# A change to a kernel

A Trainium2 kernel in raw Bass. Each change is traced through the code before it is run; then its result is given, and at the end why.

## The inputs

From the reference program:

~~~python
kernel_name = 'mk_flamingo_gated_d2_seqx_r4_da77c8'
~~~

The reference program's inputs, by name, type and shape:

~~~text
x: float32 [4, 512, 512]
fside_BxS2xS2_0: float32 [4, 512, 512]
ctx_1024: float32 [4, 512, 256]
fside_BxSx2_0: float32 [4, 512, 2]
g_xattn: float32 [2]
g_ffn: float32 [2]
L0_ffn_gate_w: float32 [8, 512]
L0_ffn_gate_b: float32 [8]
L0_ffn_W1: float32 [8, 256, 512]
L0_ffn_W2: float32 [8, 512, 256]
L0_ffn_W3: float32 [8, 256, 512]
L0_ffn_Ws1: float32 [256, 512]
L0_ffn_Ws2: float32 [512, 256]
L0_ffn_Ws3: float32 [256, 512]
L1_xattn_Wq: float32 [512, 512]
L1_xattn_Wkv: float32 [256, 1024]
L1_xattn_Wout: float32 [512, 512]
L1_xattn_bout: float32 [512]
L1_ffn_router_w: float32 [8, 512]
L1_ffn_w1: float32 [8, 512, 128]
L1_ffn_w2: float32 [8, 128, 512]
L1_ffn_w3: float32 [8, 512, 128]
~~~

## The kernel

This version passes the check below. Parts that the changes do not touch are left out, as marked.

~~~python
import math
from contextlib import ExitStack, contextmanager
import numpy as np
import concourse.bass as bass
from concourse import mybir
P = 128
F32 = mybir.dt.float32
BF16 = mybir.dt.bfloat16
F16 = mybir.dt.float16
I32 = mybir.dt.int32
U32 = mybir.dt.uint32
ALU = mybir.AluOpType
# ... lines 13 to 21 left out
class Chain:
    def __init__(self, eng, sem, base=0):
        self.eng, self.sem, self.base, self.n = eng, sem, base, 0
    def step(self, ins):
        ins.then_inc(self.sem, 1)
        self.n += 1
    def wait(self):
        self.eng.wait_ge(self.sem, self.base + self.n)
# ... lines 30 to 49 left out
def flamingo_gated_stack(nc, x, fside_sq, ctx, fside_pos, g_xattn, g_ffn, gate_w, gate_b, W1, W2, W3,
                         Ws1, Ws2, Ws3, Wq, Wkv, Wout, bout, router_w, w1, w2, w3, out):
    NB, S, D = x.shape
    TB = S // P
    NT = NB * TB
    DC = D // P
    with ExitStack() as top:
        X = top.enter_context(nc.sbuf_tensor("X", [P, NT, D], F32))
        identf = top.enter_context(nc.sbuf_tensor("identf", [P, P], F32))
# ... lines 59 to 61 left out
        PS = top.enter_context(nc.psum_tensor("PS", [P, 8, 512], F32))
# ... lines 63 to 66 left out
        before = top.enter_context(nc.sbuf_tensor("before", [P, P], BF16))
        ones_b = top.enter_context(nc.sbuf_tensor("ones_b", [P, P], BF16))
        l0_xattn(nc, X, PS, identf, identb, tg, ln_eps, before, ones_b, x, fside_sq, ctx, g_xattn, g_ffn, fside_pos, Wkv, tables, k_raw, v_dram)
        weights = top.enter_context(nc.sbuf_tensor("l0_weights", [P, 2, NT], F32))
        pos = top.enter_context(nc.sbuf_tensor("l0_pos", [P, 2, NT], I32))
        shared_w = top.enter_context(nc.sbuf_tensor("shared_w", [P, 3 * 2 * D], F32))
        xT_late = nc.dram_tensor("f0_xT", (NB // 2, P, DC, S), F32).ap()
        ys = nc.dram_tensor("f0_y", (l0_moe(NT, W1.shape[0], W1.shape[1]).tiles * P, D), F32).ap()
# ... lines 75 to 78 left out
def l0_xattn(nc, X, PS, identf, identb, tg, ln_eps, before, ones_b, x, fside_sq, ctx, g_xattn, g_ffn, fside_pos, Wkv,
             tables_dram, k_raw, v_dram):
    NB, S, D = x.shape
    TB, DC = S // P, D // P
    I0 = ctx.shape[2]
    IC = I0 // P
    with ExitStack() as s:
        def sb(name, shape, dt=F32):
            return s.enter_context(nc.sbuf_tensor(name, shape, dt))
        sem = s.enter_context(signals(nc, "l0_"))
# ... lines 89 to 125 left out
        xh = sb("xh", [P, TB, D])
        guw = sb("guw", [P, 4, D])
        dw = sb("dw", [P, 4, I0])
        stats = sb("stats", [P, NB * TB, 6])
        mv = sb("mv", [P, NB * TB, 2])
        sd = sb("sd", [P, NB * TB])
        rstd = sb("rstd", [P, NB * TB])
# ... lines 133 to 150 left out
        var_ready = sem("var_ready")
        sd_ready = sem("sd_ready")
# ... lines 153 to 163 left out
        def _(sp):
# ... lines 165 to 182 left out
        def _(pool):
# ... lines 184 to 196 left out
            for b in range(NB):
                side.pool_angles(pool, b)
                if b:
                    for t in range(TB):
                        pool.wait_ge(y_ready, (b - 1) * TB + t + 1)
                        rows = X[:, (b - 1) * TB + t, :]
# ... lines 203 to 206 left out
        def _(pe):
# ... lines 208 to 337 left out
        def _(act):
# ... lines 339 to 371 left out
            def silu(d):
                for t in range(TB):
                    act.wait_ge(hs_ready, d * TB + t + 1)
                    nc.scalar.activation(silu_g[:, t, :], hs[:, t, 0:I0], ACT.Silu).then_inc(silu_ready, 1)
            act.wait_ge(consts_ready, 5)
            def normalize(b):
# ... lines 378 to 439 left out
        def _(v):
# ... lines 441 to 458 left out
            def normalize(b):
# ... lines 460 to 464 left out
            def reduce_turned(L, b, part, bank):
                n = 2 * L.halves
                v.wait_ge(L.turned, n * b + part + 1)
                at = L.kc if part < L.halves else 0
# ... lines 469 to 533 left out
            def add_rows(b, t):
                v.wait_ge(y_ready, b * TB + t + 1)
                rows = X[:, b * TB + t, :]
# ... lines 537 to 604 left out
class Weights:
    FILLS, RING = 6, 4
    def __init__(self, nc, sb, sem, PS, identf, W13, W2, shared13, shared2, W1_d, W2_d, W3_d, Ws1, Ws2, Ws3):
        self.nc, self.PS, self.identf, self.W13, self.W2 = nc, PS, identf, W13, W2
        self.shared13, self.shared2 = shared13, shared2
        self.E, self.I, self.D = W1_d.shape
        self.IC, self.DC = self.I // P, self.D // P
# ... lines 612 to 616 left out
        rows = "(t p) d -> p t d"
# ... lines 618 to 653 left out
def moe_front(nc, X, PS, identf, ln_eps, moe, router_w, before, ones_b, gate_b, weights, pos,
              tile_set, token_of, xn_dram, W13, W2, shared_w, xT_late, tgate, raw):
    NB, TB = moe.NT // 4, 4
    D = X.shape[2]
    DC, E, I, IC = D // P, moe.E, moe.I, moe.IC
# ... lines 659 to 661 left out
    LATE = (2, 3)
    NS = moe.NT // 2
    with ExitStack() as s:
        def sb(name, shape, dt=F32):
            return s.enter_context(nc.sbuf_tensor(f"{moe.name}r_{name}", shape, dt))
        sem = s.enter_context(signals(nc, f"{moe.name}_"))
        xh = sb("xh", [P, TB, D])
        xT = [sb(f"xT{k}", [P, DC, TB * P]) for k in range(2)]
        stats = sb("stats", [P, TB, 6])
        mv = sb("mv", [P, TB, 2])
        sd = sb("sd", [P, TB])
        rstd = sb("rstd", [P, TB])
# ... lines 674 to 686 left out
        var_ready = sem("var_ready")
        sd_ready = sem("sd_ready")
        xh_ready = sem("xh_ready")
        x_turned = sem("x_turned")
        xT_ready = sem("xT_ready")
# ... lines 692 to 709 left out
        HT_ready, down_done, z_ready, added = sem("HT_ready"), sem("down_done"), sem("z_ready"), sem("added")
# ... lines 711 to 738 left out
        def _(sp):
# ... lines 740 to 744 left out
        def _(v):
# ... lines 746 to 788 left out
        def _(act):
# ... lines 790 to 847 left out
        def _(pool):
# ... lines 849 to 868 left out
        def _(pe):
# ... lines 870 to 905 left out
            def tile(j, beside, behind):
                rows, at = of_tile(j)
# ... lines 908 to 933 left out
        self.nc, self.bank, self.moe, self.before, self.ones_b, self.logits = nc, bank, moe, before, ones_b, logits
        self.gate_b_row, self.softmax_first, self.weights, self.pos = gate_b_row, softmax_first, weights, pos
# ... lines 936 to 944 left out
        self.first = sb("first", [P, NT])
# ... lines 946 to 994 left out
        last = [(k, t) for k in range(2) for t in range(self.moe.NT)][-1]
# ... lines 996 to 1100 left out
class KeyRotation:
# ... lines 1102 to 1105 left out
        self.NB, _, _, self.S = tables_dram.shape
        self.units = k_raw.shape[0]
        self.DC = self.units // self.NB
# ... lines 1109 to 1114 left out
        self.cut = sem("k_cut")
        self.parts_stored = [sem(f"k_parts_stored{k}") for k in range(2)]
        self.steps = sem("k_steps")
    def at(self, group, turn, lag):
        half = turn // 2 - lag
        batch, chunk = group + half // self.DC, half % self.DC
        number = batch * self.DC + chunk
        if isinstance(number, int) and not 0 <= number < self.units:
            return None
        return number, batch, chunk
# ... lines 1125 to 1129 left out
        unit = self.at(group, turn, 0)
# ... lines 1131 to 1135 left out
        unit = self.at(group, turn, self.LAG + 1)
# ... lines 1137 to 1144 left out
    def vector(self, v, group, turn):
        unit = self.at(group, turn, self.LAG)
        if not unit:
            return
        m, b, c = unit
        k, nv = c % 2, self.nc.vector
        raw, swapped, parts = self.raw[k][:], self.swapped[:], self.parts[k]
        ch = Chain(v, self.steps, m * self.STEPS)
        if turn % 2 == 0:
            if isinstance(m, int) and m == 0:
                v.wait_ge(self.tab_loaded, 16)
            v.wait_ge(self.raw_loaded[k], (m - k) * 8 + 16)
            v.nop(nofuse=True)
            ch.step(nv.stream_shuffle(swapped, raw, PAIR_SWAP))
            ch.wait()
            ch.step(nv.tensor_tensor(raw, raw, self.tab[:, bass.ds(b, 1), 0, :], ALU.mult))
            ch.step(nv.tensor_tensor(swapped, swapped, self.tab[:, bass.ds(b, 1), 1, :], ALU.mult))
            ch.wait()
            ch.step(nv.tensor_tensor(raw, raw, swapped, ALU.add))
        else:
            ch.n = 4
            ch.wait()
            if not (isinstance(m, int) and m < 2):
                v.wait_ge(self.parts_stored[k], (m - k) * 8)
            ch.step(nv.tensor_copy(parts[:, 0:1, :], raw))
            ch.wait()
            ch.step(nv.tensor_tensor(raw, raw, parts[:, 0:1, :], ALU.subtract))
            ch.wait()
            ch.step(nv.tensor_copy(parts[:, 1:2, :], raw))
            ch.wait()
            nv.tensor_tensor(parts[:, 2:3, :], raw, parts[:, 1:2, :], ALU.subtract).then_inc(self.cut, 1)
def expert_tiles(nc, PS, ident, moe, W13, W2, tile_set, token_of, xn_dram, y_dram, keys):
    I, IC, T, dt = moe.I, moe.IC, moe.tiles, moe.dt
    D = xn_dram.shape[1]
    DC = D // P
    U = UNROLL
    with ExitStack() as s:
        def sb(name, shape, dt=F32):
            return s.enter_context(nc.sbuf_tensor(f"{moe.name}_{name}", shape, dt))
        sem = s.enter_context(signals(nc, f"{moe.name}_"))
# ... lines 1185 to 1199 left out
        HT_ready = sem("HT_ready")
# ... lines 1201 to 1230 left out
        def _(pool):
# ... lines 1232 to 1242 left out
        def _(pe):
# ... lines 1244 to 1287 left out
        def _(act):
# ... lines 1289 to 1293 left out
            def silu(j, k):
                act.wait_ge(up_done, j + 1)
                if not (isinstance(j, int) and j < U):
                    act.wait_ge(h_ready, j - U + 1)
                nc.scalar.activation(SG[k][:], PS[:, 2 + k % 2, 0:I], ACT.Silu).then_inc(silu_ready, 1)
# ... lines 1299 to 1305 left out
        def _(v):
# ... lines 1307 to 1319 left out
        def _(sp):
# ... lines 1321 to 1328 left out
class Combine:
    def __init__(self, nc, sb, sem, X, dt, weights, pos, tgate, y_dram, ring, homes=()):
        self.nc, self.X, self.weights, self.pos, self.tgate, self.y_dram, self.ring = nc, X, weights, pos, tgate, y_dram, ring
        self.NT, D = X.shape[1], X.shape[2]
        homes = list(homes) + [sb(f"rows{n}", [P, D], dt)[:] for n in range(2 * ring - len(homes))]
        self.rows = [homes[2 * r:2 * r + 2] for r in range(ring)]
        self.tw = sb("tw", [P, 2, self.NT])
        self.tw_ready = sem("tw_ready")
        self.fetched = [sem(f"fetched{r}") for r in range(ring)]
        self.tile_added = sem("tile_added")
        self.steps = sem("combine_steps")
    def pool(self, pool, t):
        r = t % self.ring
        if t >= self.ring:
            pool.wait_ge(self.tile_added, t - self.ring + 1)
        for k in range(2):
            pool.indirect_dma_start(out=self.rows[r][k], out_offset=None, in_=self.y_dram,
                                    in_offset=bass.IndirectOffsetOnAxis(ap=self.pos[:, k, t:t + 1].bitcast(U32), axis=0),
                                    ).then_inc(self.fetched[r], 16)
    def vector_start(self, v):
        self.nc.vector.tensor_scalar(self.tw[:], self.weights[:], self.tgate, None, ALU.mult).then_inc(self.tw_ready, 1)
        v.wait_ge(self.tw_ready, 1)
    def vector(self, v, t):
        r, x = t % self.ring, self.X[:, t, :]
        ch = Chain(v, self.steps, t)
        v.wait_ge(self.fetched[r], 32 * (t // self.ring + 1))
        ch.step(self.nc.vector.scalar_tensor_tensor(x, self.rows[r][0], self.tw[:, 0, t:t + 1], x, ALU.mult, ALU.add))
        ch.wait()
        self.nc.vector.scalar_tensor_tensor(x, self.rows[r][1], self.tw[:, 1, t:t + 1], x, ALU.mult, ALU.add).then_inc(self.tile_added, 1)
def combine_and_store(nc, X, moe, weights, pos, tgate, y_dram, out):
    NT = moe.NT
    with ExitStack() as s:
        def sb(name, shape, dt=F32):
            return s.enter_context(nc.sbuf_tensor(f"{moe.name}c_{name}", shape, dt))
        sem = s.enter_context(signals(nc, f"{moe.name}c_"))
        rows = Combine(nc, sb, sem, X, moe.dt, weights, pos, tgate, y_dram, 4)
# ... lines 1365 to 1368 left out
        def _(sp):
# ... lines 1370 to 1374 left out
        def _(pool):
# ... lines 1376 to 1378 left out
        def _(v):
# ... lines 1380 to 1384 left out
def l0_ffn(nc, X, PS, identf, tg, ln_eps, before, ones_b, gate_w, gate_b, W1, W2, W3, Ws1, Ws2, Ws3,
           k_raw, tables_dram, k_parts, weights, pos, ys, shared_w, xT_late):
    E, I, D = W1.shape
    NT = X.shape[1]
    moe = l0_moe(NT, E, I)
    with ExitStack() as s:
        def sb(name, shape, dt=F32):
            return s.enter_context(nc.sbuf_tensor(f"f0_{name}", shape, dt))
# ... lines 1393 to 1400 left out
class SideJobs:
# ... lines 1402 to 1408 left out
    def __init__(self, nc, sb, sem, PS, identf, ctx, fside_pos, Wkv, tables_dram, k_raw, v_dram):
        self.nc, self.PS, self.bank, self.identf = nc, PS, PS[:, self.BANK, :], identf
        self.fside_pos, self.Wkv, self.tables_dram, self.k_raw, self.v_dram = fside_pos, Wkv, tables_dram, k_raw, v_dram
        self.NB, self.S, C = ctx.shape
        self.NPOS = fside_pos.shape[2]
        self.CC, self.TB, self.D = C // P, self.S // P, Wkv.shape[1] // 2
        self.DC, self.NH = self.D // P, self.D // HEAD
        S = self.S
# ... lines 1417 to 1420 left out
        self.pos = sb("pos", [self.NPOS, S])
# ... lines 1422 to 1461 left out
    def bank_of(self, i, job):
        n = self.jobs.index(job)
        return self.PS[:, self.SECOND[i] if i in self.SECOND and n % 2 else self.BANK, :]
# ... lines 1465 to 1474 left out
        for b, kind, n in [job for slot in (self.schedule[i][:4], self.schedule[i][4:])[half] for job in slot]:
# ... lines 1476 to 1499 left out
        for b, kind, n in self.schedule[i][slot]:
# ... lines 1501 to 1534 left out
        for b, kind, n in self.schedule[i][slot]:
# ... lines 1536 to 1572 left out
    def pool_angles(self, pool, b):
# ... lines 1574 to 1577 left out
        def do(ins):
            ch.step(ins)
            ch.wait()
# ... lines 1581 to 1609 left out
def rotate_and_cut(eng, ch, src, swapped, turned, tab, n, parts, ready):
# ... lines 1611 to 1614 left out
    ch.wait()
    ch.step(eng.tensor_tensor(turned, turned, swapped, ALU.add))
    ch.wait()
    eng.nop(nofuse=True)
    ch.step(eng.tensor_scalar(parts[0], turned, 1.0, 0.0, ALU.mult, ALU.add))
    ch.wait()
    ch.step(eng.tensor_tensor(turned, turned, parts[0], ALU.subtract))
    ch.wait()
    eng.nop(nofuse=True)
    ch.step(eng.tensor_scalar(parts[1], turned, 1.0, 0.0, ALU.mult, ALU.add))
# ... lines 1625 to 1631 stand in the diff
        self.N = len(self.DOWN)
        self.first = X.shape[1] - self.N
        self.DC = homes[0].shape[1]
        self.I = I = 2 * P
        self.IC = I // P
        self.W13, self.W2 = shared_weights(keep, I, X.shape[2])
# ... lines 1638 to 1657 stand in the diff
    def silu(self, act, n):
        act.wait_ge(self.up_done, n + 1)
        if n >= 2:
            act.wait_ge(self.gated, n - 1)
        self.nc.scalar.activation(self.SG[n % 2], self.bank(n)[:, 0:self.I], ACT.Silu).then_inc(self.silu_ready, 1)
# ... lines 1663 to 1672 left out
    def take(self, act, n):
# ... lines 1674 to 1676 left out
        self.nc.scalar.copy(self.HT[n % 2], self.bank(n)[:, 0:self.I]).then_inc(self.HT_ready, 1)
    def down(self, pe, n, c):
        if c == 0:
            pe.wait_ge(self.HT_ready, n + 1)
            in_front = [m for m in range(n) if self.DOWN[m] == self.DOWN[n]]
            if in_front:
                pe.wait_ge(self.added, in_front[-1] + 1)
        last = self.nc.tensor.matmul(self.PS[:, self.DOWN[n], :], self.HT[n % 2][:, c * P:(c + 1) * P], self.W2[:, c, :],
                                     start=(c == 0), stop=(c == self.IC - 1))
        if c == self.IC - 1:
            last.then_inc(self.down_done, 1)
    def add(self, v, n):
        v.wait_ge(self.down_done, n + 1)
        x = self.X[:, self.first + n, :]
        self.nc.vector.scalar_tensor_tensor(x, self.PS[:, self.DOWN[n], :], self.tgate, x, ALU.mult, ALU.add).then_inc(self.added, 1)
class LastStage:
    def __init__(self, nc, sem, X, PS, identf, identb, tg, ln_eps, ffn, early, xT, Q6, K6, tab, qf, swapped, parts):
        router_w, w1, w2, w3, out = ffn
        self.nc, self.X, self.PS, self.identf, self.identb, self.ln_eps = nc, X, PS, identf, identb, ln_eps
        self.router_w, self.w1, self.w2, self.w3 = router_w, w1, w2, w3
        self.E, self.D, self.I = E, D, I = w1.shape
        self.NT, self.DC, self.TB = NT, DC, TB = X.shape[1], D // P, 4
        self.NB, self.HE = NT // TB, E // 2
# ... lines 1700 to 1705 left out
        self.xT = xT
        self.xb = [Q6[0][:, k].rearrange("p h s -> p (h s)").rearrange("p (c n) -> p c n", c=DC) for k in range(2)]
        self.xh = [Z[:].rearrange("p o h s -> p (o h s)").bitcast(F32).rearrange("p (t d) -> p t d", t=TB) for Z in (Q6[1], K6[1])]
# ... lines 1709 to 1734 left out
        self.stats = piece([NT, 6])
        self.mv = piece([NT, 2])
        self.sd = piece([NT])
        self.rstd = piece([NT])
# ... lines 1739 to 1746 left out
        self.steps_norm, self.var_ready, self.sd_ready, self.xh_ready = f1("steps_norm"), f1("var_ready"), f1("sd_ready"), f1("xh_ready")
        self.x_turned, self.xT_ready, self.xb_ready = f1("x_turned"), f1("xT_ready"), f1("xb_ready")
# ... lines 1749 to 1787 left out
        TB, HE, I = self.TB, self.HE, self.I
# ... lines 1789 to 1827 left out
    def normalize(self, v, b):
# ... lines 1829 to 1836 left out
        nc, TB, E = self.nc, self.TB, self.E
# ... lines 1838 to 1858 left out
        nc, TB, E = self.nc, self.TB, self.E
# ... lines 1860 to 1872 left out
        nc, PS, TB, NB, NT = self.nc, self.PS, self.TB, self.NB, self.NT
# ... lines 1874 to 1918 left out
    def scalar_main(self, act):
        nc, PS, TB, NB, NT = self.nc, self.PS, self.TB, self.NB, self.NT
# ... lines 1921 to 1925 left out
        def silu(j, h):
            n = 2 * j + h
            act.wait_ge(self.up_done, n + 1)
            if j:
                act.wait_ge(self.hf_ready, n - 1)
            nc.scalar.activation(self.SG[h].rearrange("p e i -> p (e i)"), PS[:, 2 * h, :], ACT.Silu).then_inc(self.silu_ready, 1)
# ... lines 1932 to 1980 left out
        nc, PS, TB, DC, E, HE, NT = self.nc, self.PS, self.TB, self.DC, self.E, self.HE, self.NT
# ... lines 1982 to 2038 left out
def attention(nc, X, PS, identf, identb, ones_b, tg, ln_eps, tgate, Wq, Wout, bout, tables_dram, k_parts, v_dram, routed,
              late_work, ffn):
    NT, D = X.shape[1], X.shape[2]
    NB, TB, DC, S = NT // 4, 4, D // P, 512
# ... lines 2043 to 2046 left out
    FOUR = 4 * HEAD
    EVEN = [range(i * HEAD, (i + 1) * HEAD) for i in range(SLOTS)]
    ODD = [range(FOUR + i * HEAD, FOUR + (i + 1) * HEAD) for i in range(4)] + [range(i * HEAD, (i + 1) * HEAD) for i in range(2)]
    ROWS = (EVEN, ODD)
# ... lines 2051 to 2056 left out
    with ExitStack() as s:
        def sb(name, shape, dt=F32):
            return s.enter_context(nc.sbuf_tensor(f"a_{name}", shape, dt))
        sem = s.enter_context(signals(nc, "a_"))
        early = sb("early", [P, 2, DC, D])
        wq, xh = early[:, 0], early[:, 1]
# ... lines 2063 to 2070 left out
        xT = sb("xT", [P, DC, S])
        stats = sb("stats", [P, TB, 6])
        mv = sb("mv", [P, TB, 2])
        sd = sb("sd", [P, TB])
        rstd = sb("rstd", [P, TB])
# ... lines 2076 to 2082 left out
        OT = sb("OT", [P, S])
        rsum = sb("rsum", [P, TB, 4, 1])
# ... lines 2085 to 2091 stand in the diff
        tab_loaded = sem("tab_loaded")
        kv_loaded = [sem(f"kv_loaded{k}") for k in range(RING)]
# ... lines 2094 to 2097 left out
        var_ready, sd_ready, xh_ready, bias_added = sem("var_ready"), sem("sd_ready"), sem("xh_ready"), sem("bias_added")
        xT_ready = sem("xT_ready")
# ... lines 2100 to 2120 left out
        steps_norm, steps_rotate, steps_max, steps_out = sem("steps_norm"), sem("steps_rotate"), sem("steps_max"), sem("steps_out")
        late = LateTiles(nc, sem, X, PS, identf, late_work, E[1], (attnT[0][:], wo[:]))
        f1 = LastStage(nc, sem, X, PS, identf, identb, tg, ln_eps, ffn, early, xT, Q6, K6, tab[0], qf, swapped, parts)
# ... lines 2124 to 2134 left out
        def jobs(b, c, slot):
# ... lines 2136 to 2147 left out
            for d, when in enumerate((0, 0, 1, 2) if crowded else (0, 1, 2, 3)):
                add(when, "q", before(b, c, -3), d)
            add(3 if crowded else 4, "o", before(b, c, 1), 1)
# ... lines 2151 to 2157 stand in the diff
                add(when, "p", (b - 1, 0), (c, d))
            if (b, c) == (NB - 1, DC - 1):
# ... lines 2160 to 2163 left out
            return found
        def ups(n, parts=range(DC)):
# ... lines 2166 to 2178 stand in the diff
        def turns(eng, turn):
            for b in range(-1, NB):
                for c in range(DC):
                    turn(b, c)
            turn(NB, 0)
# ... lines 2184 to 2190 stand in the diff
        def n_ring(unit, per):
            return (unit[0] + 1) * per
        def max_heads(b, c):
            return [(before(b, c, -1), 4 + st) if st < 4 else (before(b, c, -2), st - 4) for st in range(8)]
        def n_max(unit, h, pair):
            b, c = unit
            return b * (DC * HU * 2) + c * HU * 2 + h * 2 + pair + 1
        def n_st(unit, step, h):
            b, c = unit
# ... lines 2200 to 2210 stand in the diff
            return 4 * unit[0] + unit[1] - n < 0
        ROTATE = 6
        def load_q(eng, unit, slots):
            k = unit[1]
            for i in slots:
                by_head = q_parts[bass.ds(unit[0] * DC + k, 1), Q_PART[i]].rearrange("a (h o d) s -> o d (a h) s", o=2, d=HEAD)
                for o in range(2):
                    at = ROWS[o][i]
                    eng.dma_start(Q6[k][at.start:at.stop, o], by_head[o]).then_inc(q_loaded[k], 16)
# ... lines 2220 to 2225 stand in the diff
                if not is_first(unit, RING):
                    sp.wait_ge(pv_done, n_unit(unit, 8) - RING * 8)
                for i, part in enumerate(K_PART):
                    by_head = k_parts[bass.ds(unit[0], 1), part, k * P:(k + 1) * P, :].rearrange("a (h o d) s -> o d (a h) s", o=2, d=HEAD)
                    for o in range(2):
                        at = ROWS[o][i]
                        sp.dma_start(K6[k][at.start:at.stop, o], by_head[o]).then_inc(kv_loaded[k], 16)
                sp.dma_start(V[k][:].rearrange("p t h d -> p (t h d)"), v_dram[bass.ds(unit[0], 1), k].rearrange("a p t n -> p (a t n)")).then_inc(kv_loaded[k], 16)
            def turn(b, c):
                unit = before(b, c, -3)
                if not is_unit(*unit):
                    return
                k = unit[1]
# ... lines 2239 to 2255 stand in the diff
                sp.wait_ge(parts_ready, n_unit(unit))
                u_q = q_parts[bass.ds(unit[0] * DC + k, 1)]
# ... lines 2258 to 2264 left out
        def _(pool):
# ... lines 2266 to 2312 left out
        def _(pe):
            B = PS[:, 7, :]
            def do(kind, unit, extra):
                b, c = unit
                if kind == "ex":
                    f1.turn_x(pe, b, extra)
                if kind == "el":
                    f1.router(pe, b)
                if kind == "es":
# ... lines 2322 to 2329 stand in the diff
                    if unit == (0, 0):
                        pe.wait_ge(wq_loaded, 16)
                    last = nc.tensor.matmul(B, wq[:, extra, c * P:(c + 1) * P], xT[:, extra, :], start=(extra == 0), stop=(extra == DC - 1))
                    if is_last_part(kind, extra):
# ... lines 2334 to 2340 left out
                if kind == "o":
                    pe.wait_ge(OT_ready, n_unit(unit, 2) - 1 + extra)
# ... lines 2343 to 2359 left out
            DONE = {"x": (xT_ready, lambda u, e: u[0] * DC + e + 1), "q": (qf_ready, lambda u, e: n_unit(u)),
                    "m": (mT_ready, lambda u, e: n_unit(u)), "o": (o_normed, lambda u, e: n_unit(u, 2) - 1 + e),
                    "a": (aT_ready, lambda u, e: n_unit(u)), "p": (x_added, lambda u, e: u[0] * TB + e[0] + 1),
                    "ex": (f1.xT_ready, lambda u, e: e + 1), "el": (f1.lT_ready, lambda u, e: 1), "es": (f1.logits_taken, lambda u, e: 1)}
            prior = [None]
            def turn(b, c):
# ... lines 2366 to 2372 stand in the diff
                        do(*job)
                        prior[0] = job
                    for kind, m, part in late_jobs(b, c, n):
                        if kind == "u":
                            late.up(pe, m, part)
                        if kind == "t":
                            late.turn(pe, m)
                        if kind == "d":
                            late.down(pe, m, part)
                def scores(unit, step, h):
# ... lines 2383 to 2387 left out
                    if is_first(unit) and step == 0 and h < 2:
                        pe.wait_ge(late.HT_ready, late.N)
# ... lines 2390 to 2394 left out
                def maxima(unit, h, pair):
# ... lines 2396 to 2398 left out
                    if h == 0 and pair == 0:
                        pe.wait_ge(kv_loaded[k], n_ring(unit, 16 * (2 * SLOTS + 1)))
                        pe.wait_ge(q_loaded[k], n_ring(unit, 16 * 2 * SLOTS))
# ... lines 2402 to 2408 stand in the diff
                    for o in range(2):
                        at = slice(o * FOUR, (o + 1) * FOUR)
                        last = nc.tensor.matmul(PS[:, 2 * pair + o, :], Q6[k][at, o, h // 2, t * P:(t + 1) * P], K6[k][at, o, h // 2, :],
                                                start=True, stop=True)
                    last.then_inc(scored, 1)
                def values(unit, step):
# ... lines 2415 to 2418 left out
                    if is_first(unit) and step == 0:
                        pe.wait_ge(late.added, late.N)
# ... lines 2421 to 2440 left out
            for c in range(DC):
                late.up(pe, 0, c)
            for c in range(DC):
                late.up(pe, 1, c)
            late.turn(pe, 0)
            late.down(pe, 0, 0)
            late.down(pe, 0, 1)
# ... lines 2448 to 2454 stand in the diff
            f1.tensor_main(pe, x_added)
        @block.scalar
        def _(act):
            def fill(k, part):
                if part == 0:
                    last = nc.scalar.copy(K6[k][MAX_AT[0]:MAX_AT[0] + 3, 0].rearrange("p h s -> p (h s)"),
# ... lines 2461 to 2473 left out
            late.silu(act, 0)
# ... lines 2475 to 2481 stand in the diff
                    for kind, m, part in late_jobs(b, c, n):
                        if kind == "u" and part == DC - 1:
                            late.silu(act, m)
                        if kind == "t":
                            late.take(act, m)
                    for k, part in FILLS.get((b, c), {}).get(n, []):
# ... lines 2488 to 2491 left out
                def jobs_of(n):
                    for kind, unit, extra in jobs(b, c, n):
                        if kind == "ex":
                            f1.take_x(act, unit[0], extra)
# ... lines 2496 to 2499 left out
                        if kind == "x":
# ... lines 2501 to 2507 stand in the diff
                                act.wait_ge(parts_ready, n_unit(unit) - 1)
                            nc.scalar.activation(qf[:, 0, :], PS[:, 7, :], ACT.Copy, scale=HEAD ** -0.5).then_inc(qf_ready, 1)
                        if kind == "m":
# ... lines 2511 to 2513 left out
                            nc.scalar.copy(mT[:], PS[0:3 * HU, 7, 0:S // 2].bitcast(BF16)).then_inc(mT_ready, 1)
                        if kind == "a":
                            act.wait_ge(a_turned, n_unit(unit))
                            if unit == (0, 0):
                                act.wait_ge(late.up_done, 4)
                            if unit == (1, 0):
                                act.wait_ge(rows.tile_added, NT)
                            if unit[1] == 0 and unit[0] >= 2:
                                act.wait_ge(projected, (unit[0] - 1) * TB)
                            nc.scalar.copy(attnT[unit[0] % 2][:, unit[1], :], PS[:, 7, :]).then_inc(aT_ready, 1)
                def exps(unit, step, hs):
                    if not is_unit(*unit):
                        return
                    for h in hs:
# ... lines 2528 to 2530 left out
                        if h == 0 and is_first(unit) and step == 1:
                            act.wait_ge(late.gated, late.N)
                        nc.scalar.activation(E[step % 2][:, h, :], PS[:, 4 + h % 2, :], ACT.Exp).then_inc(exp_done, 1)
                def take_sum(unit, g):
# ... lines 2535 to 2539 left out
                    nc.scalar.copy(OT[:], PS[:, 6, :]).then_inc(OT_ready, 1)
                for step in range(8):
                    nb = batch_to_norm(b, c)
                    if step == 3 and nb is not None:
                        act.wait_ge(var_ready, nb + 1)
                        nc.scalar.activation(sd[:], mv[:, :, 1], ACT.Sqrt, bias=ln_eps[:]).then_inc(sd_ready, 1)
# ... lines 2546 to 2558 left out
            act.wait_ge(st_done, n_st((NB - 1, 2), 7, 3))
# ... lines 2560 to 2572 stand in the diff
                rows.vector(v, t)
            NORM, MAXCUT = TB + 1, 4
            def turn(b, c):
                tasks = {n: [] for n in range(16)}
                def at(n, fn):
                    tasks[n].append(fn)
                for i, t in enumerate(tiles_to_add(b, c)):
                    at(10 + 4 * i, lambda t=t: add_rows(t))
                nb = batch_to_norm(b, c)
                if nb is not None:
                    chn = Chain(v, steps_norm, nb * NORM)
                    for t in range(TB):
                        def stat(t=t):
                            v.wait_ge(rows.tile_added, nb * TB + t + 1)
# ... lines 2587 to 2593 stand in the diff
                        for t in range(TB):
                            last = nc.vector.bn_aggr(mv[:, t, :], stats[:, t, :])
                        last.then_inc(var_ready, 1)
                    def normalize():
                        v.wait_ge(sd_ready, nb + 1)
                        chn.step(nc.vector.reciprocal(rstd[:], sd[:]))
                        chn.wait()
                        if nb:
                            v.wait_ge(xT_ready, nb * DC)
# ... lines 2603 to 2605 left out
                        last.then_inc(xh_ready, 1)
                    def add_bias():
                        if nb == 0:
                            v.wait_ge(tbias_loaded, 16)
                            nc.vector.tensor_scalar(tbias[:], tbias[:], tgate, None, ALU.mult).then_inc(tbias_ready, 1)
                            v.wait_ge(tbias_ready, 1)
                        v.wait_ge(xh_ready, nb + 1)
# ... lines 2613 to 2620 stand in the diff
                    def swap():
                        v.wait_ge(qf_ready, n_unit(q))
# ... lines 2623 to 2631 left out
                if is_unit(*m):
                    chm = Chain(v, steps_max, (n_unit(m) - 1) * MAXCUT)
                    def cut_max():
# ... lines 2635 to 2638 left out
                        chm.wait()
                        chm.step(nc.vector.tensor_copy(mcut[:, :, 0, :], ntop[:]))
                        chm.wait()
                        chm.step(nc.vector.tensor_tensor(ntop[:], ntop[:], mcut[:, :, 0, :], ALU.subtract))
                        chm.wait()
                        chm.step(nc.vector.tensor_copy(mcut[:, :, 1, :], ntop[:]))
                        chm.wait()
                        nc.vector.tensor_tensor(mcut[:, :, 2, :], ntop[:], mcut[:, :, 1, :], ALU.subtract).then_inc(mcut_ready, 1)
                        v.wait_ge(mcut_ready, n_unit(m))
                    at(7, cut_max)
                def outs(n):
                    for kind, unit, extra in jobs(b, c, n):
                        if kind == "o":
                            v.wait_ge(o_turned, n_unit(unit, 2) - 1 + extra)
# ... lines 2653 to 2655 left out
                            cho.wait()
# ... lines 2657 to 2661 left out
                            v.wait_ge(o_normed, n_unit(unit, 2) - 1 + extra)
# ... lines 2663 to 2706 left out
                for n in range(16):
                    unit, h = heads[n // 2]
                    pair = n % 2
                    if is_unit(*unit):
                        v.wait_ge(scored, n_max(unit, h, pair))
                        t = 2 * (h % 2) + pair
                        nc.vector.tensor_reduce(top[:, h - h % 2:h - h % 2 + 2, t], PS[:, 2 * pair:2 * pair + 2, :], AX.X, ALU.max).then_inc(maxed, 1)
# ... lines 2714 to 2740 left out
~~~

## The check

Each version is built for the chip and then run in the instruction-level simulator with its race detector on. The run must end, and the outputs must be finite and agree with the reference within bounds. A version can fail by a data race, a semaphore race, a deadlock, NaN or inf, wrong values, a read of memory that it has not written, or a refusal by the build. The simulator fills memory that was never written with NaN and refuses most reads of bytes that still belong to an earlier tile. The race detector takes semaphore waits and drains, with what follows from them, as order. Queue order serves between TensorE's matmuls and transposes, except in the row-tile case below; on another engine it does not order a compute instruction's write after an earlier compute instruction's read, whatever the distance. It also counts as data races, when nothing orders them, two engines on one PSUM bank and 32-partition quadrant, reads included; two matmuls from different row tiles of one tiling mode into one bank and quadrant; and two Pool instructions in which different Q7 cores both read or both write the same 16 partitions, the cores being counted from each operand's start partition. A wait on an engine's compute instruction covers its earlier compute instructions. Most reads of SBUF or PSUM bytes last written under another tensor's name are refused, padding included.

## Change 1, to the kernel above

~~~diff
--- before.py
+++ after.py
@@ -1625,7 +1625,7 @@
     ch.wait()
     eng.tensor_tensor(parts[2], turned, parts[1], ALU.subtract).then_inc(ready, 1)
 class LateTiles:
-    DOWN = (6, 0, 1, 2, 6, 6, 6, 6)
+    DOWN = (6, 0, 1, 6, 6, 6, 6, 6)
     def __init__(self, nc, sem, X, PS, identf, late, work, homes):
         keep, self.xT_dram, self.tgate = late
         self.nc, self.X, self.PS, self.identf, self.homes = nc, X, PS, identf, homes
@@ -1638,20 +1638,20 @@
         self.SG, self.H, self.HT = [[work[:, m, k * I:(k + 1) * I] for k in range(2)] for m in range(3)]
         def ff(name):
             return sem(f"late_{name}")
-        self.loaded = [ff(f"loaded{k}") for k in range(2)]
+        self.loaded = [[ff(f"loaded{k}_{c}") for c in range(self.DC)] for k in range(2)]
         self.up_done, self.silu_ready, self.gated, self.h_turned = ff("up_done"), ff("silu_ready"), ff("gated"), ff("h_turned")
         self.HT_ready, self.down_done, self.added = ff("HT_ready"), ff("down_done"), ff("added")
     def load(self, sp, k):
-        sp.dma_start(self.homes[k], self.xT_dram[k]).then_inc(self.loaded[k], 16)
+        for c in range(self.DC):
+            sp.dma_start(self.homes[k][:, c, :], self.xT_dram[k][:, c, :]).then_inc(self.loaded[k][c], 16)
     def bank(self, n):
         return self.PS[:, 4 + n % 2, :]
     def up(self, pe, n, c):
         k, t = n // 4, n % 4
-        if c == 0:
-            if t == 0:
-                pe.wait_ge(self.loaded[k], 16)
-            if n >= 2:
-                pe.wait_ge(self.HT_ready, n - 1)
+        if t == 0:
+            pe.wait_ge(self.loaded[k][c], 16)
+        if c == 0 and n >= 2:
+            pe.wait_ge(self.HT_ready, n - 1)
         last = self.nc.tensor.matmul(self.bank(n), self.homes[k][:, c, t * P:(t + 1) * P], self.W13[:, c, :], start=(c == 0), stop=(c == self.DC - 1))
         if c == self.DC - 1:
             last.then_inc(self.up_done, 1)
@@ -2085,7 +2085,7 @@
         attn = [keep[:, (4 + k) * S:(5 + k) * S].rearrange("p (t n) -> p t n", t=TB) for k in range(2)]
         attnT = [sb(f"attnT{k}", [P, DC, S]) for k in range(2)]
         weights, pos, ys, ffn_gate = routed
-        rows = Combine(nc, sb, sem, X, F32, weights, pos, ffn_gate, ys, 3, [attnT[1][:, d, :] for d in range(DC)])
+        rows = Combine(nc, sb, sem, X, F32, weights, pos, ffn_gate, ys, 4, [attnT[1][:, d, :] for d in range(DC)])
         wq_loaded, wo_loaded, tbias_loaded = sem("wq_loaded"), sem("wo_loaded"), sem("tbias_loaded")
         tbias_ready = sem("tbias_ready")
         ones_ready = sem("ones_ready")
@@ -2151,7 +2151,7 @@
             add(5 if crowded else 6, "a", before(b, c, 1))
             add(9, "m", before(b, c, -1))
             if crowded:
-                for d, when in enumerate((6, 7, 8, 10)):
+                for d, when in enumerate((10, 12, 13, 14) if b == 0 else (6, 7, 8, 10)):
                     add(when, "x", (b + 1, 0), d)
             add(11 if crowded else 10, "o", (b, c), 0)
             for d, when in enumerate((13, 14, 15, 15) if crowded else (12, 13, 14, 15)):
@@ -2166,13 +2166,14 @@
             return [("u", n, c) for c in parts]
         def downs(n, parts=range(2)):
             return [("d", n, c) for c in parts]
-        LATE = {(-1, 0): {9: [("g", 2, 0), ("y", 0, 0), ("y", 1, 0), ("t", 2, 0)]},
-                (-1, 2): {4: downs(2) + ups(3), 5: [("g", 3, 0), ("y", 2, 0)] + ups(4), 6: [("t", 3, 0), ("g", 4, 0)] + downs(3),
-                          7: [("y", 3, 0), ("t", 4, 0)], 8: downs(4, [0]), 9: downs(4, [1]), 10: [("y", 4, 0)] + ups(5, [0]), 11: ups(5, [1]),
-                          12: ups(5, [2]), 13: ups(5, [3]), 14: [("g", 5, 0)], 15: [("t", 5, 0)]},
-                (-1, 3): {4: downs(5), 5: [("y", 5, 0)] + ups(6, [0]), 6: ups(6, [1]), 7: ups(6, [2]), 8: ups(6, [3]), 9: [("g", 6, 0)],
-                          10: [("t", 6, 0)] + ups(7, [0]), 11: ups(7, [1]), 12: ups(7, [2]) + downs(6, [0]), 13: ups(7, [3]),
-                          14: downs(6, [1]) + [("g", 7, 0)], 15: [("y", 6, 0), ("t", 7, 0)]},
+        LATE = {(-1, 0): {9: [("y", 0, 0), ("y", 1, 0)]},
+                (-1, 2): {4: ups(2, [2, 3]) + ups(3), 5: [("g", 2, 0), ("t", 2, 0)] + downs(2), 7: [("y", 2, 0), ("g", 3, 0)],
+                          8: [("t", 3, 0)] + ups(4, [0]), 9: downs(3), 10: ups(4, [1]), 11: [("y", 3, 0)] + ups(4, [2]),
+                          12: ups(4, [3]), 13: [("g", 4, 0)] + ups(5, [0]), 14: [("t", 4, 0)] + ups(5, [1]), 15: ups(5, [2])},
+                (-1, 3): {4: ups(5, [3]) + downs(4, [0]), 5: downs(4, [1]) + ups(6, [0]), 6: [("g", 5, 0), ("y", 4, 0)] + ups(6, [1]),
+                          7: [("t", 5, 0)] + ups(6, [2]), 8: ups(6, [3]) + downs(5, [0]), 9: downs(5, [1]),
+                          10: [("g", 6, 0), ("y", 5, 0)] + ups(7, [0]), 11: [("t", 6, 0)] + ups(7, [1]), 12: ups(7, [2]) + downs(6, [0]),
+                          13: ups(7, [3]) + downs(6, [1]), 14: [("g", 7, 0), ("y", 6, 0)], 15: [("t", 7, 0)]},
                 (0, 0): {0: downs(7), 1: [("y", 7, 0)]}}
         def late_jobs(b, c, slot):
             return LATE.get((b, c), {}).get(slot, [])
@@ -2184,7 +2185,11 @@
         def is_last_part(kind, extra):
             return {"q": lambda: extra == DC - 1, "p": lambda: extra[1] == DC - 1}.get(kind, lambda: True)()
         def bank_of(kind, unit, extra):
-            return PS[:, (7, 4, 5, 6)[extra[0]], :] if kind == "p" and unit[0] == NB - 1 else PS[:, 7, :]
+            if kind == "p" and unit[0] == NB - 1:
+                return PS[:, (7, 4, 5, 6)[extra[0]], :]
+            if kind == "x" and unit[0] == 0:
+                return PS[:, (7, 3)[extra % 2], :]
+            return PS[:, 7, :]
         def n_unit(unit, per=1):
             b, c = unit
             return b * (DC * per) + (c + 1) * per
@@ -2200,11 +2205,12 @@
             return b * (DC * 32) + c * 32 + step * 4 + h + 1
         block = s.enter_context(nc.Block())
         def batch_to_norm(b, c):
-            nb = {0: b + 1 if b == -1 else None, DC - 1: b + 2}.get(c)
+            nb = {0: b + 1 if b < 1 else None, DC - 1: b + 2 if b >= 0 else None}.get(c)
             return nb if nb is not None and is_batch(nb) else None
         def tiles_to_add(b, c):
-            if b == -1 and c < 2 or b == 0:
-                first = TB + 2 * c if b == -1 else 2 * TB + 2 * c
+            turn_ = DC * b + c
+            if -DC <= turn_ < 2 - DC or 0 < turn_ <= DC:
+                first = TB + 2 * c if b == -1 else 2 * TB + 2 * (turn_ - 1)
                 return [first, first + 1]
             return []
         def is_first(unit, n=1):
@@ -2220,6 +2226,7 @@
         @block.sync
         def _(sp):
             late.load(sp, 0)
+            sp.wait_ge(rows.tile_added, 1)
             sp.dma_start(wq, Wq.rearrange("(c p) n -> p c n", p=P)).then_inc(wq_loaded, 16)
             def load_kv(unit):
                 k = unit[1]
@@ -2239,17 +2246,19 @@
                 if unit[1] == 0:
                     if not is_first(unit):
                         sp.wait_ge(parts_ready, n_unit(unit) - 1)
+                    else:
+                        sp.wait_ge(rows.tile_added, TB - 1)
                     sp.dma_start(tab[0][:], tables_dram[bass.ds(unit[0], 1)].rearrange("a p k s -> p (a k) s")).then_inc(tab_loaded, 16)
                 if not is_first(unit, RING):
                     load_kv(unit)
                 elif is_first(unit):
                     load_kv(unit)
+                    late.load(sp, 1)
                     load_kv((0, 1))
                 elif k + 1 < RING:
                     load_kv((0, k + 1))
                 if is_first(unit):
                     sp.dma_start(tbias[:], bout.partition_broadcast(P)).then_inc(tbias_loaded, 16)
-                    late.load(sp, 1)
                 if unit == (0, DC - 1):
                     sp.wait_ge(late.up_done, late.N)
                     sp.dma_start(wo[:], Wout.rearrange("(c p) n -> p c n", p=P)).then_inc(wo_loaded, 16)
@@ -2322,8 +2331,10 @@
                     f1.router_sums(pe, b)
                 if kind == "x":
                     pe.wait_ge(xh_ready, b + 1)
+                    if b == 0 and extra >= 2:
+                        pe.wait_ge(xT_ready, extra - 1)
                     for t in range(TB):
-                        last = nc.tensor.transpose(B[:, t * P:(t + 1) * P], xh[:, t, extra * P:(extra + 1) * P], identf[:])
+                        last = nc.tensor.transpose(bank_of(kind, unit, extra)[:, t * P:(t + 1) * P], xh[:, t, extra * P:(extra + 1) * P], identf[:])
                     last.then_inc(x_turned, 1)
                 if kind == "q":
                     pe.wait_ge(xT_ready, (b + 1) * DC)
@@ -2366,7 +2377,7 @@
                 def slot(n):
                     for job in jobs(b, c, n):
                         kind, unit, extra = job
-                        goes_on = {"q": lambda: extra > 0, "p": lambda: extra[1] > 0 or (unit[0] == NB - 1 and extra[0] > 0)}.get(kind, lambda: False)()
+                        goes_on = {"x": lambda: unit[0] == 0 and extra > 0, "q": lambda: extra > 0, "p": lambda: extra[1] > 0 or (unit[0] == NB - 1 and extra[0] > 0)}.get(kind, lambda: False)()
                         if prior[0] is not None and not goes_on:
                             sem_, count = DONE[prior[0][0]]
                             pe.wait_ge(sem_, count(prior[0][1], prior[0][2]))
@@ -2402,7 +2413,7 @@
                         if is_first(unit, RING):
                             pe.wait_ge(ones_ready, 4 * (k + 1))
                     if is_first(unit) and h == 0:
-                        pe.wait_ge(late.added, 3 + pair)
+                        pe.wait_ge(late.added, 3)
                     else:
                         pe.wait_ge(maxed, n_max(unit, h, pair) - 2)
                     t = 2 * (h % 2) + pair
@@ -2448,7 +2459,7 @@
             late.turn(pe, 1)
             late.down(pe, 1, 0)
             late.down(pe, 1, 1)
-            for c in range(DC):
+            for c in range(2):
                 late.up(pe, 2, c)
             turns(pe, turn)
             pe.wait_ge(maxed, NU * HU * 2)
@@ -2475,7 +2486,6 @@
             late.silu(act, 1)
             late.take(act, 0)
             late.take(act, 1)
-            late.silu(act, 2)
             def turn(b, c):
                 def slot(n):
                     jobs_of(n)
@@ -2501,7 +2511,7 @@
                             act.wait_ge(x_turned, unit[0] * DC + extra + 1)
                             if not is_first(unit):
                                 act.wait_ge(q_turned, unit[0] * DC)
-                            nc.scalar.copy(xT[:, extra, :], PS[:, 7, :]).then_inc(xT_ready, 1)
+                            nc.scalar.copy(xT[:, extra, :], bank_of(kind, unit, extra)).then_inc(xT_ready, 1)
                         if kind == "q" and is_last_part(kind, extra):
                             act.wait_ge(q_turned, n_unit(unit))
                             if not is_first(unit):
@@ -2560,13 +2570,28 @@
             f1.scalar_main(act)
         @block.vector
         def _(v):
+            first_norm = Chain(v, steps_norm)
+            def first_tile(t):
+                rows.vector(v, t)
+                v.wait_ge(rows.tile_added, t + 1)
+                first_norm.step(nc.vector.bn_stats(stats[:, t, :], X[:, t, :]))
             rows.vector_start(v)
-            rows.vector(v, 0)
+            first_tile(0)
+            first_tile(1)
             late.gate(v, 0)
-            rows.vector(v, 1)
+            first_tile(2)
             late.gate(v, 1)
-            rows.vector(v, 2)
-            rows.vector(v, 3)
+            first_tile(3)
+            first_norm.wait()
+            for t in range(TB):
+                last = nc.vector.bn_aggr(mv[:, t, :], stats[:, t, :])
+            last.then_inc(var_ready, 1)
+            v.wait_ge(sd_ready, 1)
+            first_norm.step(nc.vector.reciprocal(rstd[:], sd[:]))
+            first_norm.wait()
+            for t in range(TB):
+                last = nc.vector.tensor_scalar(xh[:, t, :], X[:, t, :], mv[:, t, 0:1], rstd[:, t:t + 1], ALU.subtract, ALU.mult)
+            last.then_inc(xh_ready, 1)
             def add_rows(t):
                 if t >= late.first:
                     v.wait_ge(late.added, t - late.first + 1)
@@ -2587,7 +2612,8 @@
                             if t == 0 and nb:
                                 v.wait_ge(sd_ready, nb)
                             chn.step(nc.vector.bn_stats(stats[:, t, :], X[:, bass.ds(nb * TB + t, 1), :].rearrange("p a d -> p (a d)")))
-                        at(t, stat)
+                        if nb:
+                            at(t, stat)
                     def aggregate():
                         chn.wait()
                         v.nop(nofuse=True)
@@ -2613,8 +2639,9 @@
                         nc.vector.tensor_tensor(X[:, bass.ds(nb * TB, TB), :], X[:, bass.ds(nb * TB, TB), :],
                                                 tbias[:].unsqueeze(1).to_broadcast([P, TB, D]), ALU.add).then_inc(bias_added, 1)
                         v.wait_ge(bias_added, nb + 1)
-                    at(4, aggregate)
-                    at(8, normalize)
+                    if nb:
+                        at(4, aggregate)
+                        at(8, normalize)
                     at(12, add_bias)
                 q = before(b, c, -3)
                 if is_unit(*q):
~~~

### Trace

1. The hunks in order.
- `DOWN`: late tile 3 moves from bank 2 to bank 6.
- `loaded` becomes 2 x DC semaphores, `load` becomes one DMA per chunk, and `up` waits per chunk.
- `Combine` ring goes 3 to 4: two more [P, 512] fp32 row buffers, one more `fetched`.
- x slots for b == 0 become 10, 12, 13, 14.
- `LATE` is rewritten.
- `bank_of` sends x of batch 0 to banks 7 and 3.
- `batch_to_norm` and `tiles_to_add` are shifted.
- SP gains two `tile_added` waits and issues `late.load(sp, 1)` earlier.
- PE x gets an `xT_ready` wait and `goes_on`; the maxima wait becomes `late.added` 3.
- The prologue ends with up(2) chunks 0 and 1 only; `late.silu(act, 2)` leaves the ACT prologue.
- ACT x copies use `bank_of`.
- DVE normalizes batch 0 in its prologue; the turn skips that for nb == 0.

2. Does every chunk get loaded before its first read? Tiles 0 and 4 have t == 0, so `pe.wait_ge(self.loaded[k][c], 16)` runs for c = 0..3 in each. Tile 5 starts at (-1,2) slot 13, after tile 4's c = 3 in slot 12. Tile 2's chunks come after tile 0's. Each semaphore receives one DMA, so 16 means that chunk has landed; the Trainium skill's page on DMA (Bandwidth & Descriptors) says that only the full 16 does. The home `wo` is overwritten only after `sp.wait_ge(late.up_done, late.N)`.

3. Can something write bank 4 while up(2) stays open from the prologue to (-1,2) slot 4? Up(2) c = 0 waits `HT_ready` 1, so tile 0's users of bank 4 are done. Until then PE writes only x and q results in banks 7 and 3. First scores wait `late.HT_ready, late.N`. The PSUM page makes the clearing by a first matmul a matter of its own bank, so the partial sum survives.

4. The late pipeline per engine, by slot.
- (-1,2) slot 4: up2 c2,3; up3 needs `HT_ready` 2, met in the prologue. ACT silu 2 and 3 need `gated` 1 and 2, also met.
- Slot 5: g2, t2 (`gated` 3), take 2, down 2 (`HT_ready` 3).
- Slot 7: y2, g3. Slot 8: t3, up4 c0 (`HT_ready` 3). Slot 9: down 3 needs `HT_ready` 4 and `added` 1.
- Slot 11: y3. Slot 12: silu 4. Slot 13: g4, up5 c0 (`HT_ready` 4). Slot 14: t4.
- (-1,3) slot 4: down 4 needs `added` 4, from y3. Slot 5: up6 c0 needs `HT_ready` 5. Slot 6: g5, y4. Slot 7: t5. Slot 8: down 5 needs `added` 5.
- Slot 10: g6, y5, up7 c0 (`HT_ready` 6). Slot 11: t6. Slot 12: down 6 needs `added` 6. Slot 14: g7, y6. Slot 15: t7.
- (0,0) slot 0: down 7 needs `added` 7; slot 1: y7.
Every awaited job stands earlier in its engine's order and none is missing or doubled. `gate` and parts of `turn` and `take` are left out; tile order within each is still ascending.

5. Is bank 6 safe for tile 3? `in_front` for n = 3 is [0], giving `added` >= 1; for n = 4 it ends in 3, giving 4. The first `values` waits `late.added, late.N`.

6. Is `late.added, 3` enough for pair 1 of the first maxima? Pair 0 uses banks 0 and 1, which held tiles 1 and 2: three adds cover them. Pair 1 uses banks 2 and 3. Bank 2 now has no late tile, but bank 3 holds x chunks 1 and 3, read by ACT. PE issues q of (0,0) in (-1,1), behind `pe.wait_ge(xT_ready, (b + 1) * DC)` = 4. The maxima start in (-1,2) slot 8, so the ACT reads are ordered first.

7. x of batch 0 in (-1,0): chunks 0,1,2,3 go to banks 7,3,7,3. Chunk 2 waits `xT_ready` 1 and chunk 3 waits 2, each freeing its own bank. The next job, q, does not go on and waits `DONE` = 4. ACT reads through the same `bank_of`.

8. DVE prologue. Each `first_tile(t)` waits `tile_added` t + 1 before bn_stats reads X. Four chain steps give `steps_norm` 4, awaited before bn_aggr. `sd_ready` 1 follows ACT's Sqrt, which waits `var_ready` 1. The reciprocal is step 5, and `NORM = TB + 1` = 5 is the base for batch 1. The aggregate's `nop` is absent here, but the wait itself remains. Does ACT reach its Sqrt without a later DVE job? It stands at step 3 of (-1,0), ahead of slot 6's x copy. In turn (-1,0) the printed late jobs before it are none; `FILLS` is left out.
xh operands are [P, 512] SBUF with [P, 1] fp32 scalars: legal.

9. Batch 1 in turn (0,0): does reuse of `stats`, `mv`, `rstd`, `xh` race? bn_stats waits `sd_ready` 1, after the old aggregates. The old tensor_scalar reads of `mv` and `rstd` are covered by `v.wait_ge(xh_ready, nb + 1)` in add_bias of batch 0. `xh` is rewritten after `xT_ready` 4. ACT's second Sqrt waits `var_ready` 2, which covers the old reciprocal's read of `sd`.
Slot order: stats 0..3, aggregate 4, Sqrt at step 3, normalize 8, x at 10, 12, 13, 14, add_bias 12. Had x stayed at 6, PE could have stalled ahead of the scores that DVE needs; 10 lies behind 8. The xT copy waits `q_turned` 4, and q of (0,3) runs in slots 0..2. q of (1,0) comes in (0,1).

10. `tiles_to_add`: turns -4, -3 give 4..7; turns 1..4 give 8, 10, 12, 14 as firsts. All of 4..15 appear once. Batch 2 normalizes in (0,3), with tiles 8..11 added in (0,1) and (0,2). Batch 3 normalizes in (1,3), after tiles 14, 15 in (1,0). ACT's wait for `tile_added` NT stands at 'a' of (1,0), in turn (1,1): satisfied by then.

11. Ring 4: tile t waits `fetched[t % 4]` at 32 * (t // 4 + 1), and the Pool refill waits `tile_added` t - 3, one past the tile that last used the slot. Four homes fill slots 0 and 1, new rows slots 2 and 3. The Pool body is left out; if it queued every gather ahead of work needed in turn (0,0), the later adds would matter, but no printed line shows that. SBUF grows by 4 KiB per partition and the total cannot be formed. Seven more semaphores join an uncounted total.

12. SP waits: `tile_added` 1 and 3 both come from the DVE prologue, which needs the tile 0 load, issued before the first wait. The `wq` load is not needed by that prologue. `tbias` still follows in the same SP turn, with no wait on add_bias before it.

13. Weighing: the riskiest new access is the pair-1 maxima matmul into bank 3 after ACT's x copies, closed by q's `pe.wait_ge(xT_ready, (b + 1) * DC)`. The reuse of `mv` is closed by add_bias's `xh_ready` wait. No printed line leads to a fault; space and the hidden Pool order remain as doubt. The forecast is a pass.

Verdict before the run: it passes the check (chance of passing: 80 in 100).

### Result

The version passed the check. It also gave the right result on a Trainium2 chip.

## Why change 1 passed

A near version deadlocked:

~~~text
DeadlockException: Deadlock detected!
simulate(): machine quiescent with 21 timeline(s) still parked — deadlock:
  core 0 I-11680: parked on SemWait { wait: SyncWait { sync_type: semaphore, id: 141, ant_name: Some("a_late_h_turned"), wait_mode: sem_ge_imm, wait_value: Some(4), wait_reg: None }, receive_overhead_ns: 4 }
  core 0 I-13451: parked on SemWait { wait: SyncWait { sync_type: semaphore, id: 110, ant_name: Some("a_scored"), wait_mode: sem_ge_imm, wait_value: Some(1), wait_reg: None }, receive_overhead_ns: 7 }
[cut]
~~~

From that version to this one:

~~~diff
--- before.py
+++ after.py
@@ -1626,5 +1626,5 @@
     eng.tensor_tensor(parts[2], turned, parts[1], ALU.subtract).then_inc(ready, 1)
 class LateTiles:
-    DOWN = (6, 0, 1, 2, 6, 6, 6, 6)
+    DOWN = (6, 0, 1, 6, 6, 6, 6, 6)
     def __init__(self, nc, sem, X, PS, identf, late, work, homes):
         keep, self.xT_dram, self.tgate = late
@@ -2168,6 +2168,6 @@
             return [("d", n, c) for c in parts]
         LATE = {(-1, 0): {9: [("y", 0, 0), ("y", 1, 0)]},
-                (-1, 2): {4: ups(2, [2, 3]) + ups(3), 5: [("g", 2, 0), ("t", 2, 0)] + downs(2), 7: [("g", 3, 0)],
-                          8: [("y", 2, 0), ("t", 3, 0)] + ups(4, [0]), 9: downs(3), 10: ups(4, [1]), 11: [("y", 3, 0)] + ups(4, [2]),
+                (-1, 2): {4: ups(2, [2, 3]) + ups(3), 5: [("g", 2, 0), ("t", 2, 0)] + downs(2), 7: [("y", 2, 0), ("g", 3, 0)],
+                          8: [("t", 3, 0)] + ups(4, [0]), 9: downs(3), 10: ups(4, [1]), 11: [("y", 3, 0)] + ups(4, [2]),
                           12: ups(4, [3]), 13: [("g", 4, 0)] + ups(5, [0]), 14: [("t", 4, 0)] + ups(5, [1]), 15: ups(5, [2])},
                 (-1, 3): {4: ups(5, [3]) + downs(4, [0]), 5: downs(4, [1]) + ups(6, [0]), 6: [("g", 5, 0), ("y", 4, 0)] + ups(6, [1]),
@@ -2414,5 +2414,5 @@
                             pe.wait_ge(ones_ready, 4 * (k + 1))
                     if is_first(unit) and h == 0:
-                        pe.wait_ge(late.added, 3 + pair)
+                        pe.wait_ge(late.added, 3)
                     else:
                         pe.wait_ge(maxed, n_max(unit, h, pair) - 2)
~~~

The easiest break is a PE–DVE cycle at the first maxima. `max_heads` puts head 0 of unit (0, 0) at steps 4 of turn (-1, 2), so DVE waits for `scored` 1 in slot 8 and 2 in slot 9. PE's matmul first needs `pe.wait_ge(late.added, 3)`, an add by the same in-order DVE. The third add, `("y", 2, 0)`, stands in slot 7, before that wait.

The near version had it in slot 8. Its message shows waits on `a_scored` 1 and on `a_late_h_turned` 4. Likely these are DVE's wait for the first maxima and ACT's `take` of tile 3, whose PE turn lay behind the blocked score. I-13451 would then never reach the add that PE needs.

Pair 1 would have hung next (not run): `3 + pair` asks for four adds, while `("y", 3, 0)` is in slot 11, behind slot 9's wait. Moving tile 3's down product to bank 6 frees bank 2, so three adds cover banks 0 and 1. Bank 6 is kept by `in_front`: tile 3 waits for one add and tile 4 for four. The first `values` waits for `late.N`. In the kernel before the change, y2 and y3 stood in slots 5 and 7, so `3 + pair` was harmless. The cycle rule comes from the code and the message.

The trace in hindsight. Step 6 decided the race side: three adds suffice once tile 3 leaves bank 2. Step 5 closed bank 6, and step 4 listed y2 at slot 7 and y3 at slot 11. The gap is that steps 4 and 6 never set `late.added` 3 against DVE's slot 8 wait for `scored`, so the main deadlock risk was left unclosed; step 13 ranked a bank 3 access first instead. Step 4 left `gate` and parts of `turn` and `take` unseen, step 8 left `FILLS`, and step 11 the Pool body, the space total and the semaphore total. The pass settles that these do not stop the build or the simulated run, and the given chip result was right as well.

To carry over. When jobs are moved between slots of engines that wait on each other, set each count that PE awaits before a matmul against the slot where the in-order DVE supplies it, and check that this slot precedes DVE's own wait for that matmul.
